# A change to a kernel

A Trainium2 kernel in raw Bass. Each change is traced through the code before it is run; then its result is given, and at the end why.

## The inputs

The reference program's inputs, by name, type and shape:

~~~text
x: float32 [16, 256, 512]
ctx_1024: float32 [16, 256, 512]
g_xattn: float32 [1]
g_ffn: float32 [1]
L0_xattn_igate_w: float32 [8, 1536]
L0_xattn_igate_b: float32 [8]
L0_xattn_fgate_w: float32 [8, 1536]
L0_xattn_fgate_b: float32 [8]
L0_xattn_ln_scale: float32 [512]
L0_ffn_router_w: float32 [16, 512]
L0_ffn_expert_gate: float32 [16, 512, 256]
L0_ffn_expert_up: float32 [16, 512, 256]
L0_ffn_expert_down: float32 [16, 256, 512]
L0_ffn_shared_gate: float32 [512, 512]
L0_ffn_shared_up: float32 [512, 512]
L0_ffn_shared_down: float32 [512, 512]
~~~

## The kernel

This version passes the check below. Parts that the changes do not touch are left out, as marked.

~~~python
from contextlib import ExitStack
import concourse.bass as bass
from concourse import mybir
F32 = mybir.dt.float32
BF16 = mybir.dt.bfloat16
I32 = mybir.dt.int32
U32 = mybir.dt.uint32
ALU = mybir.AluOpType
ACT = mybir.ActivationFunctionType
AX_X = mybir.AxisListType.X
P = 128
B, S, D = 16, 256, 512
NH, DH = 8, 64
E, I = 16, 256
IS = 512
TOPK = 2
T = B * S
ST = S // P
NT = T // P
DC = D // P
IC = I // P
SC = IS // P
# ... lines 23 to 31 left out
XRING = 4
# ... lines 33 to 35 left out
    def __init__(self, sem, per=1, start=0):
        self.sem, self.per, self.start = sem, per, start
    def upto(self, n, k=None):
        value = n * self.per + (self.per if k is None else k)
        if isinstance(value, int) and value <= 0:
            return 0
        return value + self.start
# ... lines 43 to 46 left out
        self.half = i + offset // 2
        self.par = offset % 2
    def __add__(self, k):
        return Item(self.i, self.offset + k)
def flamingo_kernel(nc, x, ctx_in, g_xattn, g_ffn, igate_w, igate_b, fgate_w, fgate_b, ln_scale,
                    router_w, expert_gate, expert_up, expert_down, shared_gate, shared_up,
                    shared_down, out):
    x_tok = x.rearrange("b (j p) d -> b p j d", p=P)
# ... lines 55 to 58 left out
    with ExitStack() as stack:
        def sb(name, shape, dt=F32):
            return stack.enter_context(nc.sbuf_tensor(name, shape, dt))
        def event(name, per=1, start=0):
            return Event(stack.enter_context(nc.semaphore(name)), per, start)
        bank = [stack.enter_context(nc.psum_tensor(f"bank{n}", [P, 512], F32)) for n in range(8)]
        TP, SM, MB, QK, HO, FF = bank[0], bank[1], bank[2:4], bank[4:6], bank[6], bank[7]
# ... lines 66 to 77 left out
        gate_wT = sb("gate_wT", [P, 2 * DC, 2 * NH])
        router_wT = sb("router_wT", [P, DC, E])
        gate_bias = sb("gate_bias", [P, 2 * NH])
        ln_row = sb("ln_row", [P, D])
        g_col = sb("g_col", [P, 2])
        tanh_g = sb("tanh_g", [P, 2])
        EW = DC * 2 * I + IC * D
        w_ring = sb("w_ring", [P, RING, EW])
        w_gu = w_ring[:, :, 0:DC * 2 * I].rearrange("p r (c i) -> p r c i", c=DC)
        w_dn = w_ring[:, :, DC * 2 * I:EW].rearrange("p r (c d) -> p r c d", c=IC)
# ... lines 88 to 94 stand in the diff
        xnT = sb("xnT", [P, 2, DC, S])
        ctxT = sb("ctxT", [P, 2, DC, S])
        ln_stat = sb("ln_stat", [P, ST, 6])
        ln_mv = sb("ln_mv", [P, ST, 2])
        ln_var = sb("ln_var", [P, ST])
        ln_rstd = sb("ln_rstd", [P, ST])
# ... lines 101 to 116 left out
        norm = sb("norm", [P, 2, ST])
# ... lines 118 to 132 left out
        x2nT = sb("x2nT", [P, DC, S])
# ... lines 134 to 152 left out
        sh_actT = sb("sh_actT", [P, SC, S])
        base_out = sb("base_out", [P, NT, D])
# ... lines 155 to 166 left out
        pad_f = sb("pad_f", [P, E])
        pad_u = sb("pad_u", [P, E], U32)
        shift = sb("shift", [P, E])
        y_slot_f = sb("y_slot_f", [P, B * ST * TOPK])
        y_slot = sb("y_slot", [P, B * ST * TOPK], U32)
# ... lines 172 to 178 stand in the diff
        hot_shift = cs_in[:, 1].rearrange("p j (n e) -> p (j n) e", e=E)
        zeros = xn[:, 0, :]
        y_at = sb("y_at", [P, 4, TOPK], U32)
        y_in = last_w[:, 0:4 * TOPK * D].rearrange("p (n k d) -> p n k d", n=4, k=TOPK)
        fin = last_w[:, 4 * TOPK * D:4 * (TOPK + 1) * D].rearrange("p (n d) -> p n d", n=4)
# ... lines 184 to 190 left out
        x_in = [event(f"x_in{k}", 16) for k in range(2)]
        c_in = [event(f"c_in{k}", 16) for k in range(2)]
        v_made = event("v_made")
        ln_step = event("ln_step", 2 * ST)
# ... lines 195 to 202 left out
        ctxT_made = event("ctxT_made", ST)
        xn_turned = event("xn_turned", ST)
        xnT_made = event("xnT_made", ST)
        gates_made = event("gates_made")
        gates_read = event("gates_read", 2)
# ... lines 208 to 215 left out
        max_log_made = event("max_log_made")
# ... lines 217 to 225 left out
        x2_made = event("x2_made", ST)
        x2n_made = event("x2n_made", ST)
        x2_turned = event("x2_turned", ST)
        x2nT_made = event("x2nT_made", ST)
        router_made = event("router_made")
        logits_made = event("logits_made")
# ... lines 232 to 239 left out
        place_step = event("place_step", 3)
# ... lines 241 to 245 left out
        sh_act_made = event("sh_act_made", SC)
        sh_down_made = event("sh_down_made", ST)
        base_made = event("base_made", ST)
# ... lines 249 to 274 left out
        N_SMALL = 8
        N_SHARED = 3
        def apart(eng):
            eng.sem_inc(stood.sem, 1)
        block = stack.enter_context(nc.Block())
# ... lines 280 to 287 stand in the diff
            for n in range(2):
                load_x(Item(0, n))
                load_ctx(Item(0, n))
            with sp.Fori(0, (B - 2) // 2) as i:
                for u in range(2):
                    b = Item(i, 2 + u)
                    sp.wait_ge(ctxT_made.sem, ctxT_made.upto(b.n - 2))
                    apart(sp)
# ... lines 296 to 302 stand in the diff
                row = sp.value_load(row_tab[0:1, bass.ds(n, 1)], min_val=0, max_val=DUMP)
                sp.dma_start(xt[:, k, :], routed_x[bass.ds(row, P), :]).then_inc(xt_in[k].sem, 16)
            sp.wait_ge(tables_made.sem, tables_made.upto(0))
            for par in range(2):
                sp.wait_ge(scattered[par].sem, scattered[par].upto(B // 2 - 1))
            sp.wait_ge(padded.sem, padded.upto(E))
            for n in range(XRING - 1):
                load_tile(n, n)
            def store_tile(t, par):
                sp.wait_ge(y_copied.sem, y_copied.upto(t))
                apart(sp)
                sp.dma_start(routed_y[bass.ds(t * P, P), :], y_out[:, par, :]).then_inc(y_stored[par].sem, 16)
            def turn(n, k, ahead=True):
                if ahead:
                    sp.wait_ge(xt_turned.sem, xt_turned.upto(n - 1))
                    apart(sp)
                    load_tile(n + XRING - 1, (k + XRING - 1) % XRING)
                store_tile(n, k % 2)
# ... lines 321 to 329 left out
            with sp.Fori(0, NT // 4) as i:
                for k in range(4):
                    n = i * 4 + k
                    sp.wait_ge(fin_made.sem, fin_made.upto(n))
                    sp.dma_start(out_tok[bass.ds(n * P, P), :], fin[:, k, :]).then_inc(out_stored[k].sem, 16)
            for k in range(4):
                sp.wait_ge(out_stored[k].sem, out_stored[k].upto(NT // 4 - 1))
        @block.gpsimd
        def _(pool):
# ... lines 339 to 386 left out
            def values(b):
                pool.wait_ge(c_in[b.par].sem, c_in[b.par].upto(b.half))
# ... lines 389 to 393 left out
            def scatter(b):
                pool.wait_ge(slots_made.sem, slots_made.upto(b.n))
                apart(pool)
                for j in range(ST):
                    for k in range(TOPK):
                        c = j * TOPK + k
                        pool.indirect_dma_start(
                            out=routed_x, in_=x2n[:, b.par, j, :], in_offset=None,
                            out_offset=bass.IndirectOffsetOnAxis(ap=slot_u[:, b.par, c:c + 1], axis=0),
                        ).then_inc(scattered[b.par].sem, 16)
# ... lines 404 to 406 left out
            def norm(b):
                rstd(b, ln_var_made, ln_var, ln_rstd, ln_rstd_made)
                values(b)
            def post_mean(b):
                rstd(b, h_var_made, h_var, h_rstd, h_rstd_made)
            def post_add(b):
# ... lines 413 to 425 stand in the diff
            step(Item(0, 2))
            with pool.Fori(0, (B - 4) // 2) as i:
                step(Item(i, 3))
                step(Item(i, 4))
            step(Item(0, B - 1), front=False)
            step(Item(0, B), front=False, attend=False)
            step(Item(0, B + 1), front=False, attend=False, route=False)
# ... lines 433 to 439 left out
            pool.wait_ge(sh_down_made.sem, sh_down_made.upto(B - 1))
# ... lines 441 to 471 left out
        def _(act):
# ... lines 473 to 491 left out
            def turn_ctx(b, j):
                act.wait_ge(ctx_turned.sem, ctx_turned.upto(b.n, j + 1))
                act.wait_ge(qk_made.sem, qk_made.upto(b.n - 2))
                turn_out(j, ctxT[:, b.par]).then_inc(ctxT_made.sem, 1)
            def turn_x(b, j):
                act.wait_ge(xn_turned.sem, xn_turned.upto(b.n, j + 1))
                turn_out(j, xnT[:, b.par]).then_inc(xnT_made.sem, 1)
            def turn(b, j):
                act.wait_ge(x2_turned.sem, x2_turned.upto(b.n, j + 1))
                act.wait_ge(sh_made.sem, sh_made.upto(b.n - 1))
                turn_out(j, x2nT[:]).then_inc(x2nT_made.sem, 1)
            def gates_act(b):
                act.wait_ge(gates_read.sem, gates_read.upto(b.n))
# ... lines 505 to 507 left out
            def max_columns(b):
                act.wait_ge(max_log_made.sem, max_log_made.upto(b.n))
# ... lines 510 to 512 left out
            def head(b, h):
                act.wait_ge(max_spread.sem, max_spread.upto(b.n, h + 1))
                act.wait_ge(c_made.sem, c_made.upto(b.n, h - 1))
                k = h % 2
                s.activation(decay[:, k, 0:S], MB[k][:, 0:S], ACT.Exp,
                             bias=key_log[:, b.par, 0, h:h + 1], scale=-1.0)
                s.activation(decay[:, k, S:TRI], MB[k][:, S:TRI], ACT.Exp,
                             bias=key_log[:, b.par, 1, h:h + 1], scale=-1.0).then_inc(decay_made.sem, 1)
            def router(b):
                act.wait_ge(gap_made.sem, gap_made.upto(b.n))
                s.activation(gap_exp[:, :], gap[:, :], ACT.Exp).then_inc(gap_exp_made.sem, 1)
            def shared(b, m):
                act.wait_ge(sh_made.sem, sh_made.upto(b.n, m + 1))
                act.wait_ge(sh_silu_made.sem, sh_silu_made.upto(b.n, m))
                s.activation(silu_t[:, :], FF[:, 0:S], ACT.Tanh, scale=0.5).then_inc(sh_tanh_made.sem, 1)
            def step(t, front=True, attend=True, route=True, rest=True):
                F, A, G, H = t + 1, t, t + -1, t + -2
                if attend:
                    head(A, 0)
                if rest:
                    shared(H, 2)
                if attend:
                    head(A, 1)
                if front:
                    turn_ctx(F, 0)
                if rest:
                    shared(H, 3)
                if attend:
                    head(A, 2)
                if front:
# ... lines 543 to 570 stand in the diff
            step(Item(0, -1), attend=False, route=False, rest=False)
            step(Item(0, 0), route=False, rest=False)
            step(Item(0, 1), rest=False)
            step(Item(0, 2))
            with act.Fori(0, (B - 4) // 2) as i:
                step(Item(i, 3))
                step(Item(i, 4))
            step(Item(0, B - 1), front=False)
            step(Item(0, B), front=False, attend=False)
# ... lines 580 to 587 left out
            def copy_y(t):
                act.wait_ge(y_made.sem, y_made.upto(t.n))
                act.wait_ge(y_stored[t.par].sem, y_stored[t.par].upto(t.half - 1))
# ... lines 591 to 608 left out
        def _(pe):
            mm, tr = nc.tensor.matmul, nc.tensor.transpose
# ... lines 611 to 614 left out
            for c in range(DC):
                last = tr(SM[:, (3 * DC + c) * 16:(3 * DC + c + 1) * 16],
                          router_rows[:, c * P:(c + 1) * P], ident[0:E, 0:E])
            last.then_inc(wT_made.sem, 1)
            pe.wait_ge(wT_copied.sem, 3)
            def turn_tile(src):
                for c in range(DC):
                    last = tr(TP[:, c * P:(c + 1) * P], src[:, c * P:(c + 1) * P], ident[:, :])
                return last
# ... lines 624 to 658 stand in the diff
                last.then_inc(gates_made.sem, 1)
# ... lines 660 to 666 stand in the diff
                   ).then_inc(cum_made.sem, 1)
            def maximum(b):
                pe.wait_ge(key_made.sem, key_made.upto(b.n))
                for j in range(ST):
                    last = tr(SM[0:NH, j * P:(j + 1) * P], key_log[:, b.par, j, :], ident[:, :])
                last.then_inc(key_turned.sem, 1)
            def max_columns(b):
                pe.wait_ge(max_step.sem, max_step.upto(b.n, 2))
                apart(pe)
                for j in range(ST):
                    last = tr(SM[:, j * NH:(j + 1) * NH], max_row[:, j * P:(j + 1) * P], ident[0:NH, 0:NH])
                last.then_inc(max_turned.sem, 1)
            def head(b, h):
                k = h % 2
                rows = slice(DH * (h % 2), DH * (h % 2) + DH)
                c = h // 2
                pe.wait_ge(xnT_made.sem, xnT_made.upto(b.n))
                pe.wait_ge(ctxT_made.sem, ctxT_made.upto(b.n))
                pe.wait_ge(max_step.sem, max_step.upto(b.n))
                pe.wait_ge(c_made.sem, c_made.upto(b.n, h - 1))
                pe.wait_ge(decay_made.sem, decay_made.upto(b.n, h - 1))
                mm(QK[k][:, 0:S], ctxT[rows, b.par, c, 0:P], xnT[rows, b.par, c, 0:S],
                   start=True, stop=True)
                mm(QK[k][:, S:TRI], ctxT[rows, b.par, c, P:S], xnT[rows, b.par, c, P:S],
                   start=True, stop=True).then_inc(qk_made.sem, 1)
                for at, n in ((0, S), (S, P)):
                    mm(MB[k][:, at:at + n], head_sel[0:96, h, :], max_parts[0:96, b.par, S - n:S],
                       start=True, stop=False)
                    last = mm(MB[k][:, at:at + P], identb[:, :], mask_b[:, :], start=False, stop=True)
                last.then_inc(max_spread.sem, 1)
            def pv(b, h):
                k = h % 2
                pe.wait_ge(c_made.sem, c_made.upto(b.n, h + 1))
                pe.wait_ge(v_made.sem, v_made.upto(b.n))
                if h % 2 == 0:
                    pe.wait_ge(heads_made.sem, heads_made.upto(b.n, h // 2))
                r = 2 * k * VW
                mm(HO[:, r:r + VW], cmat[:, k, 0:P], v_aug[:, b.par, 0, h, :], start=True, stop=True)
                mm(HO[:, r + VW:r + 2 * VW], cmat[:, k, P:S], v_aug[:, b.par, 0, h, :],
# ... lines 706 to 740 stand in the diff
                if j:
                    pe.wait_ge(base_made.sem, base_made.upto(b.n, j))
                for m in range(SC):
                    last = mm(FF[:, :], sh_actT[:, m, j * P:(j + 1) * P], sh_down[:, m, :],
                              start=(m == 0), stop=(m == SC - 1))
                last.then_inc(sh_down_made.sem, 1)
            def step(t, front=True, attend=True, route=True, rest=True):
                F, A, G, H = t + 1, t, t + -1, t + -2
# ... lines 749 to 799 stand in the diff
                    head(A, 7)
                    pv(A, 6)
# ... lines 802 to 808 stand in the diff
                    max_columns(F)
            step(Item(0, -1), attend=False, route=False, rest=False)
            step(Item(0, 0), route=False, rest=False)
            step(Item(0, 1), rest=False)
            step(Item(0, 2))
            with pe.Fori(0, (B - 4) // 2) as i:
                step(Item(i, 3))
                step(Item(i, 4))
            step(Item(0, B - 1), front=False)
            step(Item(0, B), front=False, attend=False)
            step(Item(0, B + 1), front=False, attend=False, route=False)
            pe.wait_ge(chosen_made.sem, chosen_made.upto(B - 1))
            pe.wait_ge(place_step.sem, place_step.upto(B - 1, 1))
            mm(SM[:, 0:E], ones_b[:, :], taken[:, B % 2, :], start=True, stop=True).then_inc(counts_made.sem, 1)
            pe.wait_ge(table_step.sem, TABLE_STEPS)
            tr(SM[0:1, 0:P], tile_info[:, 2:3], ident[:, :])
            tr(SM[0:1, P:2 * P], tile_info[:, 3:4], ident[:, :]).then_inc(tables_turned.sem, 1)
            def turn_rows(n, t, k):
                pe.wait_ge(xt_in[k].sem, n)
                pe.wait_ge(xtT_made.sem, xtT_made.upto(t.n - 2))
                for c in range(DC):
                    last = tr(bank[t.par][:, c * P:(c + 1) * P], xt[:, k, c * P:(c + 1) * P], ident[:, :])
                last.then_inc(xt_turned.sem, 1)
            def expert_of(t):
                return pe.value_load(expert_tab[0:1, bass.ds(t.n, 1)], min_val=0, max_val=E - 1)
            def gate_up(t):
# ... lines 835 to 839 left out
                for c in range(DC):
                    last = mm(bank[2 + t.par][:, :], xtT[:, t.par, c * P:(c + 1) * P],
                              w_gu[:, bass.ds(slot, 1), c, :].rearrange("p a i -> p (a i)"),
                              start=(c == 0), stop=(c == DC - 1))
                last.then_inc(gu_made.sem, 1)
            def turn_act(t):
                pe.wait_ge(act_made.sem, act_made.upto(t.n))
                pe.wait_ge(actT_made.sem, actT_made.upto(t.n - 1))
                for c in range(IC):
                    last = tr(bank[4][:, c * P:(c + 1) * P], act_a[:, t.par, c * P:(c + 1) * P], ident[:, :])
                last.then_inc(act_turned.sem, 1)
            def down(t):
# ... lines 852 to 854 left out
                for c in range(IC):
                    last = mm(bank[5 + t.par][:, :], act_aT[:, t.par, c * P:(c + 1) * P],
                              w_dn[:, bass.ds(slot, 1), c, :].rearrange("p a i -> p (a i)"),
                              start=(c == 0), stop=(c == IC - 1))
                last.then_inc(y_made.sem, 1)
# ... lines 860 to 880 left out
        def _(dve):
# ... lines 882 to 884 left out
            v.tensor_copy(gate_wT[:, :, :], pe_w[:, 0:2 * DC, :]).then_inc(wT_copied.sem, 1)
            v.tensor_copy(router_wT[:, :, :], pe_w[:, 3 * DC:4 * DC, :]).then_inc(wT_copied.sem, 1)
            dve.wait_ge(wT_copied.sem, 2)
            v.tensor_tensor(gate_wT[:, DC:2 * DC, :], pe_w[:, 2 * DC:3 * DC, :], gate_wT[:, DC:2 * DC, :],
                            ALU.add).then_inc(wT_copied.sem, 1)
            dve.wait_ge(act_const.sem, 1)
            v.tensor_scalar(ln_row[:, :], ln_row[:, :], tanh_g[:, 0:1], None, ALU.mult
                            ).then_inc(wT_copied.sem, 1)
            dve.wait_ge(wT_copied.sem, 4)
            dve.wait_ge(pool_const.sem, POOL_CONSTS)
            def base_tile(b, j):
                return base_out[:, bass.ds(b.n * ST + j, 1), :].rearrange("p a d -> p (a d)")
            def norm_front(b):
# ... lines 898 to 904 stand in the diff
                    v.bn_aggr(ln_mv[:, j, :], ln_stat[:, j, :]).then_inc(ln_step.sem, 1)
                dve.wait_ge(ln_step.sem, ln_step.upto(b.n))
                v.tensor_scalar(ln_var[:, :], ln_mv[:, :, 1], LN_EPS, None, ALU.add
                                ).then_inc(ln_var_made.sem, 1)
# ... lines 909 to 915 stand in the diff
                v.tensor_tensor(gates[:, :, :], SM[:, 0:ST * 16].rearrange("p (j n) -> p j n", j=ST),
                                gate_bias[:, :].unsqueeze(1).to_broadcast([P, ST, 2 * NH]),
                                ALU.add).then_inc(gates_read.sem, 1)
                dve.wait_ge(gates_read.sem, gates_read.upto(b.n, 1))
                forget = gates[:, :, NH:2 * NH]
                v.scalar_tensor_tensor(f_abs[:, :, :], forget, -1.0, forget, ALU.mult, ALU.max
                                       ).then_inc(gates_read.sem, 1)
                dve.wait_ge(f_ln_made.sem, f_ln_made.upto(b.n))
                v.scalar_tensor_tensor(log_f[:, :, :], gates[:, :, NH:2 * NH], 0.0, f_ln[:, :, :],
                                       ALU.min, ALU.subtract).then_inc(log_f_made.sem, 1)
# ... lines 926 to 932 left out
            def maximum(b):
                dve.wait_ge(key_turned.sem, key_turned.upto(b.n))
                v.tensor_copy(key_row[:, :], SM[0:NH, 0:S]).then_inc(max_step.sem, 1)
# ... lines 936 to 950 left out
            def max_columns(b):
                dve.wait_ge(max_turned.sem, max_turned.upto(b.n))
                v.tensor_tensor(max_log[:, :, :], SM[:, 0:ST * NH].rearrange("p (j n) -> p j n", j=ST),
                                cum_f[:, :, :], ALU.add).then_inc(max_log_made.sem, 1)
            def head(b, h):
                k = h % 2
                dve.wait_ge(qk_made.sem, qk_made.upto(b.n, h + 1))
                dve.wait_ge(decay_made.sem, decay_made.upto(b.n, h + 1))
                dve.wait_ge(pv_made.sem, pv_made.upto(b.n, h - 1))
                v.scalar_tensor_tensor(cmat[:, k, :], QK[k][:, 0:TRI], QK_SCALE, decay[:, k, :],
                                       ALU.mult, ALU.mult).then_inc(c_made.sem, 1)
            def out_pair(b, q):
# ... lines 963 to 965 left out
                v.scalar_tensor_tensor(norm[:, :, :], pair[:, :, :, DH], -1.0,
                                       norm_floor[:, b.par, :, 2 * q:2 * q + 2].rearrange("p j h -> p h j"),
                                       ALU.mult, ALU.max).then_inc(norm_step.sem, 1)
# ... lines 969 to 977 left out
                v.tensor_tensor(
                    heads[:, :, 2 * q * DH:(2 * q + 2) * DH].rearrange("p j (h d) -> p h j d", h=2),
                    pair[:, :, :, 0:DH], norm_inv[:, :, :].unsqueeze(3).to_broadcast([P, 2, ST, DH]),
                    ALU.mult).then_inc(heads_made.sem, 1)
            def post_mean(b):
                dve.wait_ge(heads_made.sem, heads_made.upto(b.n))
                apart(dve)
                for j in range(ST):
                    v.bn_stats(h_stat[:, j, :], heads[:, j, :]).then_inc(post_step.sem, 1)
# ... lines 987 to 991 left out
                v.tensor_scalar(h_var[:, :], h_mv[:, :, 1], LN_EPS, None, ALU.add).then_inc(h_var_made.sem, 1)
                for j in range(ST):
                    v.scalar_tensor_tensor(heads[:, j, :], heads[:, j, :], h_mv[:, j, 0:1], ln_row[:, :],
                                           ALU.subtract, ALU.mult).then_inc(post_step.sem, 1)
            def post_add(b):
                dve.wait_ge(post_step.sem, post_step.upto(b.n, 3 * ST))
# ... lines 998 to 1004 stand in the diff
                    apart(dve)
                    v.bn_stats(x2_stat[:, j, :], base_tile(b, j)).then_inc(post_step.sem, 1)
                for j in range(ST):
                    dve.wait_ge(post_step.sem, post_step.upto(b.n, 3 * ST + j + 1))
# ... lines 1009 to 1011 left out
                v.tensor_scalar(x2_var[:, :], x2_mv[:, :, 1], LN_EPS, None, ALU.add
                                ).then_inc(x2_var_made.sem, 1)
            def post_norm(b):
                dve.wait_ge(x2_rstd_made.sem, x2_rstd_made.upto(b.n))
                dve.wait_ge(scattered[b.par].sem, scattered[b.par].upto(b.half - 1))
                for j in range(ST):
                    v.tensor_scalar(x2n[:, b.par, j, :], base_tile(b, j), x2_mv[:, j, 0:1],
                                    x2_rstd[:, j:j + 1], ALU.subtract, ALU.mult).then_inc(x2n_made.sem, 1)
            def router(b):
# ... lines 1021 to 1026 stand in the diff
                    v.max(top8[:, j, :], logits[:, j, :]).then_inc(top_step.sem, 1)
                    dve.wait_ge(top_step.sem, top_step.upto(b.n, 2 * j + 1))
                    apart(dve)
                    v.max_index(top8_at[:, j, :], top8[:, j, :], logits[:, j, :]).then_inc(top_step.sem, 1)
                v.tensor_tensor(gap[:, :], top8[:, :, 1], top8[:, :, 0], ALU.subtract
# ... lines 1032 to 1050 left out
                v.tensor_scalar(gap_den[:, :], gap_exp[:, :], 1.0, None, ALU.add).then_inc(w_step.sem, 1)
# ... lines 1052 to 1057 left out
                v.tensor_scalar(all_w[:, bass.ds(b.n, 1), :].rearrange("p a n -> p (a n)"),
                                top_w[:, :, :].rearrange("p j k -> p (j k)"), tanh_g[:, 1:2], None,
                                ALU.mult).then_inc(route_kept.sem, 1)
# ... lines 1061 to 1063 left out
            def rank(b):
                dve.wait_ge(ranks_made.sem, ranks_made.upto(b.n))
                v.tensor_tensor(place[:, :, :], SM[:, 0:ST * E].rearrange("p (j n) -> p j n", j=ST),
                                expert_row[:, :].unsqueeze(1).to_broadcast([P, ST, E]), ALU.add
                                ).then_inc(place_step.sem, 1)
                dve.wait_ge(place_step.sem, place_step.upto(b.n, 1))
                v.tensor_tensor(place_pick[:, :, :].rearrange("p (j k) e -> p j k e", j=ST), one_hot[:, :, :, :],
                                place[:, :, :].unsqueeze(2).to_broadcast([P, ST, TOPK, E]), ALU.mult
                                ).then_inc(place_step.sem, 1)
                dve.wait_ge(place_step.sem, place_step.upto(b.n, 2))
                v.tensor_reduce(slot_f[:, :], place_pick[:, :, :], AX_X, ALU.add).then_inc(place_step.sem, 1)
                dve.wait_ge(place_step.sem, place_step.upto(b.n, 3))
                dve.wait_ge(scattered[b.par].sem, scattered[b.par].upto(b.half - 1))
                v.tensor_copy(slot_u[:, b.par, :], slot_f[:, :]).then_inc(slots_made.sem, 1)
                v.tensor_copy(all_slot[:, bass.ds(b.n, 1), :].rearrange("p a n -> p (a n)"), slot_f[:, :]
                              ).then_inc(route_kept.sem, 1)
            def shared(b, m):
                dve.wait_ge(sh_tanh_made.sem, sh_tanh_made.upto(b.n, m + 1))
                dve.wait_ge(sh_act_made.sem, sh_act_made.upto(b.n, m))
                v.scalar_tensor_tensor(silu_g[:, :], silu_t[:, :], 1.0, FF[:, 0:S], ALU.add, ALU.mult
                                       ).then_inc(sh_silu_made.sem, 1)
                dve.wait_ge(sh_silu_made.sem, sh_silu_made.upto(b.n, m + 1))
                dve.wait_ge(sh_down_made.sem, sh_down_made.upto(b.n - 1))
                v.scalar_tensor_tensor(sh_actT[:, m, :], silu_g[:, :], 0.5, FF[:, S:2 * S], ALU.mult, ALU.mult
                                ).then_inc(sh_act_made.sem, 1)
            def shared_down(b, j):
                dve.wait_ge(sh_down_made.sem, sh_down_made.upto(b.n, j + 1))
                v.scalar_tensor_tensor(base_tile(b, j), FF[:, :], tanh_g[:, 1:2], base_tile(b, j),
                                       ALU.mult, ALU.add
                                       ).then_inc(base_made.sem, 1)
            def step(t, front=True, attend=True, route=True, rest=True):
# ... lines 1095 to 1137 stand in the diff
                    head(A, 7)
# ... lines 1139 to 1144 stand in the diff
                if front:
                    max_columns(F)
            step(Item(0, -1), attend=False, route=False, rest=False)
            step(Item(0, 0), route=False, rest=False)
            step(Item(0, 1), rest=False)
            step(Item(0, 2))
            with dve.Fori(0, (B - 4) // 2) as i:
# ... lines 1152 to 1187 left out
            v.tensor_copy(expert_tab[:, :], SM[0:1, P:2 * P]).then_inc(tables_made.sem, 1)
# ... lines 1189 to 1222 left out
            def place_rows(n, k):
                v.tensor_copy(y_at[:, k, :], y_slot[:, bass.ds(n * TOPK, TOPK)]).then_inc(y_at_made.sem, 1)
            weights = all_w[:, :, :].rearrange("p b n -> p (b n)")
            def combine(lap, k, more=True):
                n = lap * 4 + k
                dve.wait_ge(y_got[k].sem, y_got[k].upto(lap))
                v.scalar_tensor_tensor(y_in[:, k, 0, :], y_in[:, k, 0, :], weights[:, bass.ds(n * TOPK, 1)],
                                       base_out[:, bass.ds(n, 1), :].rearrange("p a d -> p (a d)"),
                                       ALU.mult, ALU.add).then_inc(fin_step.sem, 1)
# ... lines 1232 to 1271 left out
~~~

## The check

Each version is built for the chip and then run in the instruction-level simulator with its race detector on. The run must end, and the outputs must be finite and agree with the reference within bounds. A version can fail by a data race, a semaphore race, a deadlock, NaN or inf, wrong values, a read of memory that it has not written, or a refusal by the build. The simulator fills memory that was never written with NaN and refuses most reads of bytes that still belong to an earlier tile.

## Change 1, to the kernel above

~~~diff
--- before.py
+++ after.py
@@ -88,7 +88,7 @@
         sh_w = w_ring[:, 2:4, :].rearrange("p r n -> p (r n)").rearrange("p (w c i) -> p w c i", w=3, c=DC)
         sh_gate, sh_up, sh_down = (sh_w[:, k] for k in range(3))
         last_w = w_ring[:, 0:2, :].rearrange("p r n -> p (r n)")
-        xs = sb("xs", [P, 2, ST, D])
+        xt = sb("xt", [P, XRING, D])
         cs_in = sb("cs_in", [P, 2, ST, D])
         v_aug = sb("v_aug", [P, 2, ST, NH, VW])
         xn = sb("xn", [P, ST, D])
@@ -172,7 +172,6 @@
         first_tab = sb("first_tab", [1, E], I32)
         row_tab = sb("row_tab", [1, P], I32)
         expert_tab = sb("expert_tab", [1, P], I32)
-        xt = xs[:, :, :, :].rearrange("p a j d -> p (a j) d")
         xtT = xnT[:, :, 0:2, :].rearrange("p a c s -> p a (c s)")
         act_t, act_g, act_a, act_aT = (ctxT[:, :, k, :] for k in range(4))
         y_out = cs_in[:, 0]
@@ -280,8 +279,8 @@
         @block.sync
         def _(sp):
             def load_x(b):
-                sp.dma_start(xs[:, b.par, :, :], x_tok[bass.ds(b.n, 1)].rearrange("a p j d -> (a p) j d")
-                             ).then_inc(x_in[b.par].sem, 16)
+                sp.dma_start(base_out[:, bass.ds(b.n * ST, ST), :],
+                             x_tok[bass.ds(b.n, 1)].rearrange("a p j d -> (a p) j d")).then_inc(x_in[b.par].sem, 16)
             def load_ctx(b):
                 sp.dma_start(cs_in[:, b.par, :, :], c_tok[bass.ds(b.n, 1)].rearrange("a p j d -> (a p) j d")
                              ).then_inc(c_in[b.par].sem, 16)
@@ -296,7 +295,7 @@
                     sp.wait_ge(v_made.sem, v_made.upto(b.n - 2))
                     apart(sp)
                     load_ctx(b)
-                    sp.wait_ge(x2_made.sem, x2_made.upto(b.n - 2))
+                    sp.wait_ge(x_in[b.par].sem, x_in[b.par].upto(b.half - 1))
                     apart(sp)
                     load_x(b)
             def load_tile(n, k):
@@ -413,13 +412,13 @@
                 rstd(b, x2_var_made, x2_var, x2_rstd, x2_rstd_made)
             def step(t, front=True, attend=True, route=True, rest=True):
                 F, A, G, H = t + 1, t, t + -1, t + -2
+                if rest:
+                    scatter(H)
+                if front:
+                    norm(F)
                 if route:
                     post_mean(G)
                     post_add(G)
-                if front:
-                    norm(F)
-                if route:
-                    scatter(G)
             step(Item(0, -1), attend=False, route=False, rest=False)
             step(Item(0, 0), route=False, rest=False)
             step(Item(0, 1), rest=False)
@@ -543,28 +542,26 @@
                     turn_ctx(F, 1)
                 if attend:
                     head(A, 3)
-                if route:
-                    turn(G, 0)
+                if front:
+                    turn_x(F, 0)
                 if attend:
                     head(A, 4)
-                if route:
-                    turn(G, 1)
-                if attend:
-                    head(A, 5)
-                if front:
-                    turn_x(F, 0)
-                if route:
-                    router(G)
                 if front:
                     turn_x(F, 1)
                     gates_act(F)
                 if attend:
+                    head(A, 5)
+                if route:
+                    turn(G, 0)
+                if attend:
                     head(A, 6)
                 if route:
+                    turn(G, 1)
                     shared(G, 0)
                 if attend:
                     head(A, 7)
                 if route:
+                    router(G)
                     shared(G, 1)
                 if front:
                     max_columns(F)
@@ -624,35 +621,38 @@
             def turn(b, j, front):
                 pe.wait_ge(x2n_made.sem, x2n_made.upto(b.n, j + 1))
                 pe.wait_ge(x2nT_made.sem, x2nT_made.upto(b.n, j))
-                if j == 0:
-                    if front:
-                        pe.wait_ge(ctxT_made.sem, ctxT_made.upto(b.n + 2))
-                    else:
-                        pe.wait_ge(xnT_made.sem, xnT_made.upto(B - 1))
+                if front:
+                    pe.wait_ge(xnT_made.sem, xnT_made.upto(b.n + 2))
+                else:
+                    pe.wait_ge(xnT_made.sem, xnT_made.upto(B - 1))
                 turn_tile(x2n[:, b.par, j, :]).then_inc(x2_turned.sem, 1)
             def turn_ctx(b, j):
                 pe.wait_ge(c_in[b.par].sem, c_in[b.par].upto(b.half))
                 pe.wait_ge(ctxT_made.sem, ctxT_made.upto(b.n, j))
                 pe.wait_ge(xnT_made.sem, xnT_made.upto(b.n - 1))
+                pe.wait_ge(x2nT_made.sem, x2nT_made.upto(b.n - 3))
                 turn_tile(cs_in[:, b.par, j, :]).then_inc(ctx_turned.sem, 1)
-            def turn_x(b, j, route):
+            def turn_x(b, j):
                 pe.wait_ge(xn_made.sem, xn_made.upto(b.n, j + 1))
-                if j:
-                    pe.wait_ge(xnT_made.sem, xnT_made.upto(b.n, j))
-                elif route:
-                    pe.wait_ge(x2nT_made.sem, x2nT_made.upto(b.n - 2))
-                else:
-                    pe.wait_ge(ctxT_made.sem, ctxT_made.upto(b.n))
+                pe.wait_ge(ctxT_made.sem, ctxT_made.upto(b.n))
+                pe.wait_ge(xnT_made.sem, xnT_made.upto(b.n, j))
                 turn_tile(xn[:, j, :]).then_inc(xn_turned.sem, 1)
-            def gates_pe(b, route, attend):
+            def gates_pe(b, H_b):
                 pe.wait_ge(xnT_made.sem, xnT_made.upto(b.n))
                 pe.wait_ge(ctxT_made.sem, ctxT_made.upto(b.n))
-                if route:
-                    pe.wait_ge(logits_made.sem, logits_made.upto(b.n - 2))
-                elif attend:
-                    pe.wait_ge(max_log_made.sem, max_log_made.upto(b.n - 1))
+                pe.wait_ge(max_log_made.sem, max_log_made.upto(b.n - 1))
+                pe.wait_ge(place_step.sem, place_step.upto(b.n - 3, 1))
+                if H_b is not None:
+                    pe.wait_ge(sh_act_made.sem, sh_act_made.upto(H_b.n))
+                    pe.wait_ge(base_made.sem, base_made.upto(H_b.n, 1))
                 for j in range(ST):
                     for c in range(2 * DC):
+                        if H_b is not None and c % 4 == 0:
+                            m = 2 * j + c // 4
+                            down = mm(FF[:, :], sh_actT[:, m, P:2 * P], sh_down[:, m, :],
+                                      start=(m == 0), stop=(m == SC - 1))
+                            if m == SC - 1:
+                                down.then_inc(sh_down_made.sem, 1)
                         src = (xnT if c < DC else ctxT)[:, b.par, c % DC, j * P:(j + 1) * P]
                         last = mm(SM[:, j * 16:(j + 1) * 16], src, gate_wT[:, c, :],
                                   start=(c == 0), stop=(c == 2 * DC - 1))
@@ -660,7 +660,7 @@
             def cumulate(b, route):
                 pe.wait_ge(log_f_made.sem, log_f_made.upto(b.n))
                 if route:
-                    pe.wait_ge(place_step.sem, place_step.upto(b.n - 2, 1))
+                    pe.wait_ge(logits_made.sem, logits_made.upto(b.n - 2))
                 mm(SM[:, 0:NH], upto_f[:, :], log_f[:, 0, :], start=True, stop=True)
                 mm(SM[:, NH:2 * NH], ones_f[:, :], log_f[:, 0, :], start=True, stop=False)
                 mm(SM[:, NH:2 * NH], upto_f[:, :], log_f[:, 1, :], start=False, stop=True
@@ -706,35 +706,35 @@
                    start=True, stop=False)
                 mm(HO[:, r + VW:r + 2 * VW], cmat[:, k, S:TRI], v_aug[:, b.par, 1, h, :],
                    start=False, stop=True).then_inc(pv_made.sem, 1)
-            def router(b, attend):
-                pe.wait_ge(x2nT_made.sem, x2nT_made.upto(b.n))
-                if attend:
-                    pe.wait_ge(max_log_made.sem, max_log_made.upto(b.n + 1))
-                for j in range(ST):
-                    for c in range(DC):
-                        last = mm(SM[:, j * E:(j + 1) * E], x2nT[:, c, j * P:(j + 1) * P],
-                                  router_wT[:, c, :], start=(c == 0), stop=(c == DC - 1))
-                last.then_inc(router_made.sem, 1)
-            def rank(b, front):
+            def rank(b, attend):
                 pe.wait_ge(chosen_made.sem, chosen_made.upto(b.n, 2))
-                if front:
-                    pe.wait_ge(gates_read.sem, gates_read.upto(b.n + 2))
+                if attend:
+                    pe.wait_ge(max_log_made.sem, max_log_made.upto(b.n + 2))
                 mm(SM[:, 0:E], before_b[:, :], chosen[:, 0, :], start=True, stop=False)
                 mm(SM[:, 0:E], ones_b[:, :], taken[:, b.par, :], start=False, stop=True)
                 mm(SM[:, E:2 * E], before_b[:, :], chosen[:, 1, :], start=True, stop=False)
                 mm(SM[:, E:2 * E], ones_b[:, :], taken_mid[:, :], start=False, stop=True
                    ).then_inc(ranks_made.sem, 1)
-            def shared(b, m):
+            def shared(b, m, front):
                 pe.wait_ge(weights_in.sem, weights_in.upto(N_SHARED - 1))
                 pe.wait_ge(x2nT_made.sem, x2nT_made.upto(b.n))
                 if m:
                     pe.wait_ge(sh_act_made.sem, sh_act_made.upto(b.n, m))
                 else:
                     pe.wait_ge(base_made.sem, base_made.upto(b.n - 1))
-                for at, w in ((0, sh_gate), (S, sh_up)):
+                if m == 0:
+                    pe.wait_ge(place_step.sem, place_step.upto(b.n - 1, 1))
+                    if front:
+                        pe.wait_ge(gates_read.sem, gates_read.upto(b.n + 2))
+                for n, (at, w) in enumerate(((0, sh_gate), (S, sh_up))):
                     for c in range(DC):
                         last = mm(FF[:, at:at + S], w[:, c, m * P:(m + 1) * P], x2nT[:, c, :],
                                   start=(c == 0), stop=(c == DC - 1))
+                        if m == 0:
+                            logit = mm(SM[:, n * E:(n + 1) * E], x2nT[:, c, n * P:(n + 1) * P],
+                                       router_wT[:, c, :], start=(c == 0), stop=(c == DC - 1))
+                    if m == 0 and n == 1:
+                        logit.then_inc(router_made.sem, 1)
                 last.then_inc(sh_made.sem, 1)
             def shared_down(b, j):
                 pe.wait_ge(sh_act_made.sem, sh_act_made.upto(b.n))
@@ -749,51 +749,51 @@
                 if attend:
                     head(A, 0)
                 if rest:
-                    shared(H, 2)
+                    rank(H, attend)
+                    shared(H, 2, front)
                 if attend:
                     head(A, 1)
                     pv(A, 0)
                 if front:
                     turn_ctx(F, 0)
                 if rest:
-                    shared(H, 3)
+                    shared(H, 3, front)
                 if attend:
                     head(A, 2)
+                if front:
+                    turn_ctx(F, 1)
+                if attend:
                     pv(A, 1)
-                if front:
-                    turn_ctx(F, 1)
                 if rest:
                     shared_down(H, 0)
                 if attend:
                     head(A, 3)
+                if front:
+                    turn_x(F, 0)
+                if attend:
+                    pv(A, 2)
+                    head(A, 4)
+                if front:
+                    turn_x(F, 1)
+                if attend:
+                    pv(A, 3)
+                if rest and not front:
+                    shared_down(H, 1)
+                if front:
+                    gates_pe(F, H if rest else None)
+                if attend:
+                    head(A, 5)
                 if route:
                     turn(G, 0, front)
                 if attend:
-                    pv(A, 2)
-                if rest:
-                    shared_down(H, 1)
-                if attend:
-                    head(A, 4)
+                    pv(A, 4)
+                    head(A, 6)
                 if route:
                     turn(G, 1, front)
                 if attend:
-                    pv(A, 3)
-                    head(A, 5)
-                if front:
-                    turn_x(F, 0, route)
-                if attend:
-                    pv(A, 4)
-                if route:
-                    router(G, attend)
-                if front:
-                    turn_x(F, 1, route)
-                    gates_pe(F, route, attend)
-                if attend:
-                    head(A, 6)
                     pv(A, 5)
                 if route:
-                    shared(G, 0)
-                    rank(G, front)
+                    shared(G, 0, front)
                 if front:
                     cumulate(F, route)
                 if attend:
@@ -802,7 +802,7 @@
                 if front:
                     maximum(F)
                 if route:
-                    shared(G, 1)
+                    shared(G, 1, front)
                 if attend:
                     pv(A, 7)
                 if front:
@@ -898,7 +898,7 @@
                 dve.wait_ge(x_in[b.par].sem, x_in[b.par].upto(b.half))
                 apart(dve)
                 for j in range(ST):
-                    v.bn_stats(ln_stat[:, j, :], xs[:, b.par, j, :]).then_inc(ln_step.sem, 1)
+                    v.bn_stats(ln_stat[:, j, :], base_tile(b, j)).then_inc(ln_step.sem, 1)
                 for j in range(ST):
                     dve.wait_ge(ln_step.sem, ln_step.upto(b.n, j + 1))
                     apart(dve)
@@ -909,7 +909,7 @@
                 dve.wait_ge(ln_rstd_made.sem, ln_rstd_made.upto(b.n))
                 dve.wait_ge(xn_turned.sem, xn_turned.upto(b.n - 1))
                 for j in range(ST):
-                    v.tensor_scalar(xn[:, j, :], xs[:, b.par, j, :], ln_mv[:, j, 0:1], ln_rstd[:, j:j + 1],
+                    v.tensor_scalar(xn[:, j, :], base_tile(b, j), ln_mv[:, j, 0:1], ln_rstd[:, j:j + 1],
                                     ALU.subtract, ALU.mult).then_inc(xn_made.sem, 1)
             def gates_dve(b):
                 dve.wait_ge(gates_made.sem, gates_made.upto(b.n))
@@ -998,7 +998,7 @@
                 dve.wait_ge(h_rstd_made.sem, h_rstd_made.upto(b.n))
                 for j in range(ST):
                     v.scalar_tensor_tensor(base_tile(b, j), heads[:, j, :], h_rstd[:, j:j + 1],
-                                           xs[:, b.par, j, :], ALU.mult, ALU.add
+                                           base_tile(b, j), ALU.mult, ALU.add
                                            ).then_inc(x2_made.sem, 1)
                 for j in range(ST):
                     dve.wait_ge(x2_made.sem, x2_made.upto(b.n, j + 1))
@@ -1021,6 +1021,7 @@
                 dve.wait_ge(router_made.sem, router_made.upto(b.n))
                 v.tensor_copy(logits[:, :, :], SM[:, 0:ST * E].rearrange("p (j n) -> p j n", j=ST)
                               ).then_inc(logits_made.sem, 1)
+            def top(b):
                 dve.wait_ge(logits_made.sem, logits_made.upto(b.n))
                 apart(dve)
                 for j in range(ST):
@@ -1095,43 +1096,42 @@
                 F, A, G, H = t + 1, t, t + -1, t + -2
                 if attend:
                     head(A, 0)
+                if rest:
+                    rank(H)
+                if front:
+                    norm_front(F)
+                if rest:
+                    shared(H, 2)
+                if attend:
+                    head(A, 1)
                 if route:
                     post_mean(G)
                 if rest:
-                    shared(H, 2)
-                if attend:
-                    head(A, 1)
+                    shared(H, 3)
+                if attend:
+                    head(A, 2)
                 if route:
                     post_add(G)
                 if rest:
-                    shared(H, 3)
-                if attend:
-                    head(A, 2)
+                    shared_down(H, 0)
+                if attend:
                     out_pair(A, 0)
+                    head(A, 3)
+                    head(A, 4)
+                    out_pair(A, 1)
                 if route:
                     post_norm(G)
                 if rest:
-                    shared_down(H, 0)
-                if attend:
-                    head(A, 3)
-                if front:
-                    norm_front(F)
-                if rest:
                     shared_down(H, 1)
-                if attend:
-                    head(A, 4)
-                    out_pair(A, 1)
+                if front:
+                    gates_dve(F)
+                if attend:
                     head(A, 5)
-                if route:
-                    router(G)
-                if front:
-                    gates_dve(F)
-                if attend:
                     head(A, 6)
                     out_pair(A, 2)
                 if route:
+                    router(G)
                     shared(G, 0)
-                    rank(G)
                 if front:
                     cumulate(F)
                 if attend:
@@ -1139,6 +1139,7 @@
                 if front:
                     maximum(F)
                 if route:
+                    top(G)
                     shared(G, 1)
                 if attend:
                     out_pair(A, 3)
~~~

### Trace

1. The diff in order.
   - Allocation: `xs` [P,2,ST,D] goes and `xt` [P,XRING,D] becomes its own tensor. The view `xt = xs...` goes.
   - SP: `load_x` writes `base_out[:, ds(b.n*ST, ST), :]`. Its wait changes from `x2_made(b-2)` to `x_in[par].upto(half-1)`.
   - Pool: the order becomes scatter(H), norm(F), post_mean(G), post_add(G).
   - ACT: turn_x and gates_act move before head 5, turn(G) after it, and router(G) after head 7.
   - PE waits on TP (bank 0) change in turn, turn_ctx and turn_x. Waits on SM (bank 1) change in gates_pe, cumulate and rank.
   - PE: logits move into `shared(b, 0)`. Second-half shared_down moves into `gates_pe`, in FF (bank 7). The step is reordered.
   - DVE: x is read from `base_tile`, `top` is split from `router`, and the step is reordered.

2. Space and shapes. `xs` took 2*2*512*4 = 8192 bytes and `xt` takes 4*512*4 = 8192, so there is no growth. The DMA destination is [128,2,512] and the source `(a p) j d` with a=1 is [128,2,512]. Indices run to 15*2+2 = 32 = NT. The partition is dim 0 and the dynamic offset lies along the row.

3. Can a load of x overwrite live bytes? Each batch owns two tiles of `base_out`. b=0,1 load tiles 0..3, and the loop loads b=2..15 into tiles 4..31. The first DVE access is `v.bn_stats(ln_stat..., base_tile(b, j))` behind `x_in[b.par].upto(b.half)`. Post_add writes the tile a step later on the same engine, after waits on `ln_step`, `ln_rstd_made` and `h_rstd_made`. Its output and addend are identical addresses, an elementwise update with no shifted overlap. Dropping the `x2_made` wait therefore removes no needed order. Whether left-out setup lines view `base_out` cannot be seen.

4. Can two loads mix on one `x_in`? For b=2 SP waits 16, for b=4 it waits 32, for b=14 it waits 112. Each load starts only after the previous one of its parity posted all 16. The DMA page warns about two DMAs in flight on one semaphore; `x_in[b.par].upto(b.half - 1)` prevents that. DVE's wait of 16*(half+1) can be met only by its own load.

5. `xt` is now written only by `load_tile` and read by `turn_rows` behind `xt_in[k]`. Its reuse waits on `xt_turned`. No earlier phase touches those bytes.

6. Pool order. scatter(H) runs for t=2..17, giving H=0..15, so every batch is scattered once. It waits `slots_made(H)`, which DVE now produces in rank(H) just after head(A,0). DVE then runs norm_front(F), post_mean(G), post_add(G), the order in which Pool serves them. Could `values(F)` overwrite `v_aug` while pv(F-2) reads it, since post_mean(G) no longer precedes it? Its own wait may lie in left-out lines. But the rstd before it is fed by `ln_var_made(F)`, and DVE issues norm_front(F) after out_pair(G,3) of the previous step, which consumed all of G's pv results. The order holds either way.

7. Scatter buffers. post_norm(G) writes `x2n[par]` after `scattered(G-2)`, issued at Pool step t-1. rank(H) waits `scattered(H-2)` before writing `slot_u`. scatter(H) cannot start until rank(H) has passed that wait, so increments of two scatters of one parity do not mix.

8. TP on PE is used as ctx0, ctx1, x0, x1, turn0, turn1.
   - turn_ctx(F) waits `xnT_made(F-1)` and `x2nT_made(F-3)`. F-3 is the previous step's G, whose turns were last in the bank.
   - turn_x waits `ctxT_made(F)` and `xnT_made(F,j)`.
   - turn(G) waits `xnT_made(G+2)`, with G+2 = F, and `x2nT_made(G,j)`.
   
   At t=-1, F-3=-3 gives zero; at t=2 the wait is for batch 0. With no front, `xnT_made.upto(B - 1)` covers the last x. Each ACT read is finished before PE writes.

9. SM on PE is used as rank(H), gates(F), logits(G), cumulate(F), maximum(F), max_columns(F).
   - rank waits `max_log_made(H+2)`, which is A, the last reader. Without attend, `chosen_made(H,2)` follows the logits copy.
   - gates waits `place_step.upto(F-3,1)`: 1 for F=3, 3*12+1 = 37 for F=15. For F=2 the value is -2, returned as 0, and no rank has run.
   - logits wait `place_step(G-1,1)` and `gates_read(G+2)`.
   - cumulate waits `logits_made(F-2)`.
   
   Every DVE read is closed before the next PE write. The final counts matmul waits `place_step(B-1,1)`.

10. Does interleaving break accumulation? In `gates_pe`, j=0 with c=0,4 gives m=0,1 and j=1 gives m=2,3, so FF starts at m=0 and stops at m=3. The gate groups lie in SM. The PSUM page limits a `first_mm` clear to its own bank, so neither clears the other. In `shared(b,0)` FF and SM are again different banks, and within each the two column groups run one after another. Logit row block n pairs `x2nT[:, c, n*P:(n+1)*P]` with `SM[:, n*E:...]`, complete after n=1, where `router_made` is raised.

11. FF reuse. shared_down(H,0) waits all `sh_act_made(H)`. The moved half waits `base_made(H,1)`. shared(G,0) waits `base_made(H)` in full. `sh_down_made` still gets two increments per batch: one in shared_down(H,0), one from the `down` matmul or, without front, from shared_down(H,1). t=15,16,17 take that separate call. `x2nT` is rewritten by ACT only after all `sh_made(b-1)`; the logits matmuls precede m=1..3 on PE, where matmuls complete in program order.

12. Single copies across the split. top(G) rewrites `chosen`, `one_hot` and `taken`, and rank(H) must be done first. DVE rank(H) waits `ranks_made(H)` near the start of the step and top(G) stands near its end. `heads` is rewritten by out_pair(A,0), after post_add(G).

13. Is there a cycle? Middle step t=5, so F=6, G=4, H=3.
    - PE pv(5,2) needs out_pair(5,0). Before it DVE has post_add(4), needing only Pool, and shared_down(3,0), already issued by PE.
    - gates_pe(6) needs turn_x on ACT after head 4, whose PE part is issued, and `base_made(3,1)`, earlier on DVE.
    - DVE shared_down(3,1) needs the matmuls inside gates_pe. PE's path there needs c_made 4 and out_pair 0, both earlier on DVE.
    - DVE gates_dve(6) needs ACT gates_act, before ACT head 5. DVE head 5 follows it.
    - PE turn(4,0) needs post_norm(4), earlier than gates_dve.
    - shared(4,0) needs ACT turn(4,1) after head 6, issued by PE.
    - cumulate needs router(4) on DVE. DVE head 6 and out_pair 2 need only pv 5.
    - top(4) needs ACT router, after head 7. ACT shared(4,1) follows it, as on DVE.
    
    No loop forms in the printed waits. At t=-1 only the front parts run, with nonpositive waits.

14. Step 6 rested on `ln_var_made(F)` and DVE program order; norm_front also waits `xn_turned(F-1)`, which does not weaken it. Nothing found breaks order, counts or values. The riskiest new access is the early DMA of x into `base_out`, closed by one private region per batch and `dve.wait_ge(x_in[b.par].sem, x_in[b.par].upto(b.half))`. What remains open is a left-out alias or wait, so a pass is forecast.

Verdict before the run: it passes the check (chance of passing: 84 in 100).

### Result

The version passed the check.

## Why change 1 passed

A near version deadlocked:

~~~text
DeadlockException: Deadlock detected!
simulate(): machine quiescent with 6 timeline(s) still parked — deadlock:
  Core 0: DVE waits for SP, SP waits for DVE.
  The program has branches, so an instruction said to be still to come may never run.
  Core 0: DVE is stuck at I-4317 (EventSemaphore, just before kernel.py:902): x_in0 (Sem107) is 16 and must be >= 32. SP I-82 (DMACopy, kernel.py:283) would add 16, but comes 1 instruction after I-81, where SP is stuck.
[cut]
~~~

From that version to this one (the hunks that bear on the fault; 5 others are left out):

~~~diff
--- before.py
+++ after.py
@@ -281,6 +280,6 @@
         def _(sp):
             def load_x(b):
-                sp.dma_start(xs[:, b.par, :, :], x_tok[bass.ds(b.n, 1)].rearrange("a p j d -> (a p) j d")
-                             ).then_inc(x_in[b.par].sem, 16)
+                sp.dma_start(base_out[:, bass.ds(b.n * ST, ST), :],
+                             x_tok[bass.ds(b.n, 1)].rearrange("a p j d -> (a p) j d")).then_inc(x_in[b.par].sem, 16)
             def load_ctx(b):
                 sp.dma_start(cs_in[:, b.par, :, :], c_tok[bass.ds(b.n, 1)].rearrange("a p j d -> (a p) j d")
@@ -297,5 +296,5 @@
                     apart(sp)
                     load_ctx(b)
-                    sp.wait_ge(x2_made.sem, x2_made.upto(b.n - 2))
+                    sp.wait_ge(x_in[b.par].sem, x_in[b.par].upto(b.half - 1))
                     apart(sp)
                     load_x(b)
~~~

The easiest place to break is DVE's new order: `norm_front(F)` now precedes `post_add(G)`, with G = F-2. `norm_front` starts with `dve.wait_ge(x_in[b.par].sem, x_in[b.par].upto(b.half))`.

In the near version SP still holds `load_x(b)` behind `x2_made.upto(b.n - 2)`. For b=2 that is 2 increments, which only `post_add` of batch 0 gives. DVE reaches it in the same step, after `norm_front` of batch 2.

The message fits. `x_in0` is 16 (batch 0 loaded) and must be >= 32 (batch 2). The load I-82 comes just after I-81, where SP is stuck, and DVE and SP wait for each other. The text does not name I-81's semaphore; `x2_made` is the likely one, being the DVE-signalled wait just before `load_x`. In the original kernel DVE ran `post_add(G)` before `norm_front(F)`.

Here `sp.wait_ge(x_in[b.par].sem, x_in[b.par].upto(b.half - 1))` asks only for the previous load of that parity, 16 for b=2. The old wait protected the two-slot `xs`. It can go because `base_out[:, bass.ds(b.n * ST, ST), :]` gives each batch its own two tiles. The new wait keeps two loads of one parity from being in flight together on one semaphore, which the Trainium skill's DMA page warns about. The deadlock rule comes from the code and the message.

On a chip. No chip run of this version is shown, and a pass in the simulator leaves that open.

The trace in hindsight. The forecast was right. Steps 3 and 4 decided it: private tiles, and the waits 16, 32 and 112.

Step 3, "a step later": `norm_front` of a batch runs at t=b-1 and `post_add` at t=b+1, two steps later. Step 13, "DVE head 6 and out_pair 2 need only pv 5": head 6 also waits 7 `qk_made` and 7 `decay_made` of the batch, and `pv_made` only to 5, that is pv 0 to 4.

Step 13 left DVE `norm_front(6)` waiting on SP's load out of its cycle search. That is the edge that deadlocked the near version, and step 3 judged the dropped wait only for overwriting.

Steps 6 and 12 leaned on left-out lines. The pass settles step 14's open alias or wait for the simulator only.

To carry over. When an engine's steps are reordered so that a consumer of a load precedes the release of its old buffer, follow the loader's wait back to the instruction that signals it. If a private buffer replaces the shared one, and the reader waits for the loads on a semaphore one by one, not for their total, check that what remains still keeps one load in flight per semaphore.
